# A change to a kernel

A Trainium2 kernel in Tile for eight cores. Each change is traced through the code before it is run; then its result is given, and at the end why.

## The inputs

From the reference program:

~~~python
kernel_name = 'mk_flamingo_gated_d1_seqx_r4_7771a1'
~~~

The reference program's inputs, by name, type and shape, before any split over the cores:

~~~text
x: bfloat16 [4, 1024, 256]
ctx_1024: bfloat16 [4, 154, 256]
g_xattn: bfloat16 [1]
g_ffn: bfloat16 [1]
L0_xattn_Wq: bfloat16 [256, 256]
L0_xattn_bq: bfloat16 [256]
L0_xattn_Wk: bfloat16 [256, 256]
L0_xattn_bk: bfloat16 [256]
L0_xattn_Wv: bfloat16 [256, 256]
L0_xattn_bv: bfloat16 [256]
L0_xattn_Wo: bfloat16 [256, 256]
L0_xattn_bo: bfloat16 [256]
L0_ffn_w_fc: bfloat16 [1024, 256]
L0_ffn_b_fc: bfloat16 [1024]
L0_ffn_w_proj: bfloat16 [256, 1024]
L0_ffn_b_proj: bfloat16 [256]
~~~

## The kernel

This version passes the check below.

~~~python
import contextlib
import ml_dtypes
import numpy as np
import concourse.bass as bass
import concourse.tile as tile
from concourse import mybir
from concourse.libnrt import PhysicalAddress, get_dma_mask_from_physical, logical_to_physical_core_id
ALL = ("core_a", "core_b", "hbm")
AB = ("core_a", "core_b")
GROUPS = [list(range(8))]
BF = mybir.dt.bfloat16
F32 = mybir.dt.float32
U16 = mybir.dt.uint16
U32 = mybir.dt.uint32
AF = mybir.ActivationFunctionType
OP = mybir.AluOpType
AX = mybir.AxisListType
B, S, D, H = 4, 1024, 256, 16
NK = 154
QR = NK // 2
NM = (S - NK) // 2
M0 = 128 - QR
FF = 1024
NEG = -1e10
TINY = float(2.0 ** -126)
ORDER = """
qb0 vPe x12 qb1 W11 qk0 x13 x11 qk2 rd0 qk3 rd2 qk4 rd3 qk1 rd4 kq6_0 bn2 kq6_1 rd1 ex6_0 ag2 kq0_0 vv2 bn1
ex6_1 rs2 ag1 qk5 vv1 kq0_1 ex0_0 nm2 rs1 rd5 bn3 y2 kq12_1 ag3 ex0_1 vv3 nm1 kq12_0 xr2 rs3 ex12_1 fs0 xe2
ex12_0 xc2 nm3 xa2:POOL y1 av fe0:DVE y3 xr1 tgl xt2 xe1 ps ri ob xr3 ot xe3 fs1 pe:ACT aT xc3 xv2:ACT xc1 wp
xa3:POOL xa1:DVE fe1:ACT F2_0 x10 bn0 F2_1 G2_0 ag0 vv0 xt3 rs0 R2_0 G2_1 xt1 xv3:DVE xv1:ACT e2_0 nm0 W8 F3_0
c2_0 R2_1 y0 A2_0:POOL F1_0 xr0 G3_0 e2_1 c2_1 xe0 F1_1 xc0 R3_0 G1_0 xa0:POOL T2_0 R1_0 A2_1:POOL G1_1 xt0
F3_1 e3_0 xv0:ACT c3_0 e1_0 V2_0:ACT c1_0 R1_1 F0_1 A1_0:POOL G3_1 e1_1 T2_1 c1_1 R3_1 G0_1 A3_0:POOL F0_0
V2_1:ACT e3_1 R0_1 T1_0 A1_1:POOL G0_0 S2_0 V1_0:DVE T3_0 R0_0 S1_0 V3_0:ACT c3_1 e0_1 e0_0 T1_1 A3_1:DVE S2_1
V1_1:ACT c0_0 c0_1 A0_0:POOL A0_1:DVE T3_1 S1_1 O2 V3_1:ACT T0_1 O1 T0_0 V0_1:ACT S3_0 V0_0:DVE S3_1 S0_0 O3
S0_1 O0
"""
SENT = (2, 1, 3, 0)
def input_shard_spec():
    return {
        "x": (AB, None, None),
        "ctx_1024": (AB, None, None),
        "L0_ffn_w_fc": (ALL, None),
        "L0_ffn_w_proj": (None, ALL),
    }
def _consts():
    eye = np.eye(128, dtype=np.float32)
    z = np.zeros((128, 120), np.float32)
    z[np.arange(128), 56 + np.arange(128) // 16] = 1.0
    toe = np.zeros((128, NK + QR), np.float32)
    u = np.arange(NK + QR)[None, :]
    q = np.arange(128)[:, None]
    toe[(u - QR) > q] = NEG
    return eye, z, toe
def kernel(tc: tile.TileContext, ins: dict, outs: list) -> None:
    nc = tc.nc
    out = outs[0]
    eye, z, toe = _consts()
    c0 = nc.inline_tensor(np.concatenate([eye, z], 1).astype(ml_dtypes.bfloat16), name="c_eye_z")
    c1 = nc.inline_tensor(toe[:QR].astype(ml_dtypes.bfloat16), name="c_toe")
    es = contextlib.ExitStack()
    with es:
        es.enter_context(tc.manual_schedule(engines={
            mybir.EngineType.PE, mybir.EngineType.DVE, mybir.EngineType.Activation, mybir.EngineType.Pool}))
        sb = es.enter_context(tc.sbuf_pool(name="sb", bufs=1))
        wk = es.enter_context(tc.sbuf_pool(name="wk", bufs=4))
        ph = es.enter_context(tc.psum_pool(name="ph", bufs=3))
        pt = es.enter_context(tc.psum_pool(name="pt", bufs=2))
        px = es.enter_context(tc.psum_pool(name="px", bufs=1))
        pf = es.enter_context(tc.psum_pool(name="pf", bufs=2))
        def hbank():
            return ph.tile([128, 512], F32, name="hbank", tag="hbank")
        def tbank():
            return pt.tile([128, 1024], BF, name="tbank", tag="tbank")
        def fbank():
            return pf.tile([128, 512], F32, name="fbank", tag="fbank")
        ones = sb.tile([128, 128], BF, name="ones")
        nc.vector.memset(ones[:], 1.0)
        mhalf = sb.tile([128, 4], F32, name="mhalf")
        nc.vector.memset(mhalf[:], -0.5)
        fb = px.tile([128, 128], F32, name="fillb", tag="fillb")
        def fill(lhsT, rhs, n):
            for _ in range(n):
                nc.tensor.matmul(fb[0:lhsT.shape[1], 0:rhs.shape[1]], lhsT=lhsT, rhs=rhs, start=True, stop=True)
        par_sp = nc.sync.partition_id() % 2
        ctx = sb.tile([QR, 2, D], BF, name="ctx")
        nc.scalar.dma_start(out=ctx[:], in_=ins["ctx_1024"][0].rearrange("(t p) d -> p t d", p=QR))
        wsh = sb.tile([128, 512], BF, name="wsh")
        nc.scalar.dma_start(out=wsh[:, 0:256], in_=ins["L0_ffn_w_fc"][:, :])
        nc.scalar.dma_start(out=wsh[:, 256:512].rearrange("p (h k) -> p h k", h=2),
                            in_=ins["L0_ffn_w_proj"][:, :].rearrange("(h p) k -> p h k", p=128))
        def wload(name, eng):
            t = sb.tile([128, 2, D], BF, name="w_" + name)
            eng.dma_start(out=t[:], in_=ins[name][:, :].rearrange("(t p) n -> p t n", p=128))
            return t
        xt = sb.tile([128, 4, D], BF, name="xt")
        xin = ins["x"][0]
        nc.sync.dma_start(out=xt[0:QR, 0, :], in_=xin[bass.ds(par_sp * QR + 2 * NM, QR), :])
        nc.sync.dma_start(out=xt[QR:128, 0, :], in_=xin[bass.ds(par_sp * NM, M0), :])
        cz = sb.tile([128, 248], BF, name="cz")
        nc.scalar.dma_start(out=cz[:], in_=c0[:])
        wkk = wload("L0_xattn_Wk", nc.scalar)
        wo = wload("L0_xattn_Wo", nc.scalar)
        wq = wload("L0_xattn_Wq", nc.sync)
        nc.sync.dma_start(out=xt[:, 1:4, :],
                          in_=xin[bass.ds(par_sp * NM + M0, 384), :].rearrange("(p t) d -> p t d", t=3))
        maskb = sb.tile([QR, NK], BF, name="maskb")
        nc.sync.dma_start(out=maskb[:], in_=c1[:, bass.ds(QR - par_sp * QR, NK)])
        warm = sb.tile([128, 1], F32, name="warm")
        nc.scalar.activation(out=warm[:], in_=mhalf[:, 0:1], func=AF.Tanh)
        g2 = sb.tile([128, 2], BF, name="g2")
        brow = sb.tile([1, 4, D], BF, name="brow")
        auxF = sb.tile([128, FF], BF, name="auxF")
        auxP = sb.tile([128, D], BF, name="auxP")
        nc.vector.memset(auxF[:], 0.0)
        nc.vector.memset(auxP[:], 0.0)
        nc.gpsimd.dma_start(out=brow[:, 2, :], in_=ins["L0_xattn_bv"][:].unsqueeze(0))
        wv = wload("L0_xattn_Wv", nc.gpsimd)
        for i, n in ((1, "L0_xattn_bk"), (0, "L0_xattn_bq"), (3, "L0_xattn_bo")):
            nc.gpsimd.dma_start(out=brow[:, i, :], in_=ins[n][:].unsqueeze(0))
        nc.gpsimd.dma_start(out=g2[:, 0:1], in_=ins["g_xattn"][:].unsqueeze(0).to_broadcast([128, 1]))
        nc.sync.dma_start(out=g2[:, 1:2], in_=ins["g_ffn"][:].unsqueeze(0).to_broadcast([128, 1]))
        nc.sync.dma_start(out=auxF[16:17, :], in_=ins["L0_ffn_b_fc"][:].unsqueeze(0))
        nc.sync.dma_start(out=auxP[64:65, :], in_=ins["L0_ffn_b_proj"][:].unsqueeze(0))
        ident = cz[:, 0:128]
        def Z(c, n):
            return cz[:, 128 + 56 - c:128 + 56 - c + n]
        txa = sb.tile([128, 4, 384], BF, name="txa")
        cha = sb.tile([128, 4, 128], BF, name="cha")
        nc.vector.memset(txa[:, :, 256:384], 0.0)
        nc.vector.memset(txa[:, :, 272:273], 1.0)
        nc.vector.memset(cha[:], 0.0)
        nc.vector.memset(cha[:, :, 64:65], 1.0)
        tx = [txa[:, t, :] for t in range(4)]
        ch = [cha[:, t, :] for t in range(4)]
        fill(ones[:], ones[:], 19)
        tg = sb.tile([128, 2], F32, name="tg")
        vP = sb.tile([QR, 2, H, 17], BF, name="vP")
        nc.vector.memset(vP[:, :, :, 16:17], 1.0)
        ys = [sb.tile([128, D], F32, name="y%d" % t) for t in range(4)]
        onek = sb.tile([1, NK], BF, name="onek")
        nc.vector.memset(onek[:], 1.0)
        x1 = sb.tile([128, 4, D], F32, name="x1")
        mv = sb.tile([128, 5, 2], F32, name="mv")
        st = sb.tile([128, 5, 6], F32, name="st")
        ve = sb.tile([128, 5], F32, name="ve")
        rs = sb.tile([128, 5], F32, name="rs")
        nmu = sb.tile([128, 5], F32, name="nmu")
        def bn(i):
            nc.vector.bn_stats(out=st[:, i, :], in_=x1[:, i, :])
        def ag(i):
            nc.vector.bn_aggr(out=mv[:, i, :], in_=st[:, i, :])
        def vv(i):
            nc.vector.tensor_scalar(out=ve[:, i:i + 1], in0=mv[:, i, 1:2], scalar1=1e-5, scalar2=None, op0=OP.add)
        def rstd(i):
            nc.gpsimd.tensor_tensor(out=rs[:, i:i + 1], in0=ve[:, i:i + 1], in1=mhalf[:, 0:1], op=OP.pow)
        def negmu(i):
            nc.vector.scalar_tensor_tensor(out=nmu[:, i:i + 1], in0=mv[:, i, 0:1], scalar=-1.0,
                                           in1=rs[:, i:i + 1], op0=OP.mult, op1=OP.mult)
        def norm(i, dst, src):
            nc.scalar.activation(out=dst, in_=src, func=AF.Identity, scale=rs[:, i:i + 1], bias=nmu[:, i:i + 1])
        def pnorm(i):
            negmu(i)
            norm(i, ys[i][:], x1[:, i, :])
        csp = fbank()
        for kk in range(2):
            for t in range(2):
                nc.tensor.matmul(csp[:, kk:kk + 1], lhsT=ctx[:, t, 128 * kk:128 * kk + 128],
                                 rhs=ones[0:QR, 0:1], start=(t == 0), stop=(t == 1))
        cmT = sb.tile([128, 2], BF, name="cmT")
        nc.vector.tensor_scalar(out=cmT[:], in0=csp[:, 0:2], scalar1=1.0 / NK, scalar2=None, op0=OP.mult)
        fill(ones[:], ones[:], 18)
        ctxTp = tbank()
        for kk in range(2):
            for t in range(2):
                nc.tensor.transpose(ctxTp[:, 256 * kk + 128 * t:256 * kk + 128 * t + QR],
                                    ctx[:, t, 128 * kk:128 * kk + 128], ident[0:QR, 0:QR])
        ctxT = sb.tile([128, 2, NK], BF, name="ctxT")
        nc.scalar.copy(out=ctxT[:].rearrange("p k (t j) -> p k t j", t=2),
                       in_=ctxTp[:, 0:512].rearrange("p (k t j) -> p k t j", k=2, t=2)[:, :, :, 0:QR])
        vmp = fbank()
        for m in range(2):
            nc.tensor.matmul(vmp[:, m:m + 1], lhsT=brow[:, 2, 128 * m:128 * m + 128], rhs=ones[0:1, 0:1],
                             start=True, stop=False)
            for kk in range(2):
                nc.tensor.matmul(vmp[:, m:m + 1], lhsT=wv[:, kk, 128 * m:128 * m + 128], rhs=cmT[:, kk:kk + 1],
                                 start=False, stop=(kk == 1))
        wam = sb.tile([128, 16], BF, name="wam")
        w3 = wsh[:].rearrange("p (b k) -> p b k", k=32)
        wc = sb.tile([128, 16], BF, name="wc")
        we = sb.tile([128, 16], BF, name="we")
        wt = sb.tile([128, 512], BF, name="wt")
        wt3 = wt[:].rearrange("p (b k) -> p b k", k=32)
        wqz = sb.tile([128, 512], BF, name="wqz")
        xn = sb.tile([128, D], BF, name="xn")
        vmB = sb.tile([128, 2, 128], BF, name="vmB")
        nc.vector.tensor_reduce(out=wam[:], in_=w3, axis=AX.X, op=OP.max, apply_absolute_value=True)
        nc.vector.bn_stats(out=st[:, 4, :], in_=xt[:, 0, :])
        nc.vector.tensor_scalar(out=we[:].bitcast(U16), in0=wam[:].bitcast(U16), scalar1=0x7F80,
                                scalar2=None, op0=OP.bitwise_and)
        nc.vector.bn_aggr(out=mv[:, 4, :], in_=st[:, 4, :])
        nc.vector.tensor_scalar(out=wc[:], in0=we[:], scalar1=TINY, scalar2=24.0, op0=OP.max, op1=OP.mult)
        nc.vector.tensor_scalar(out=ve[:, 4:5], in0=mv[:, 4, 1:2], scalar1=1e-5, scalar2=None, op0=OP.add)
        wcb = wc[:].unsqueeze(2).to_broadcast([128, 16, 32])
        nc.vector.tensor_tensor(out=wt3, in0=w3, in1=wcb, op=OP.add)
        rstd(4)
        negmu(4)
        norm(4, xn[:], xt[:, 0, :])
        nc.vector.tensor_copy(out=vmB[:], in_=vmp[:, 0:2].unsqueeze(2).to_broadcast([128, 2, 128]))
        nc.vector.tensor_tensor(out=wqz[:].rearrange("p (b k) -> p b k", k=32), in0=wt3, in1=wcb, op=OP.subtract)
        nc.scalar.activation(out=tg[:, 0:1], in_=g2[:, 0:1], func=AF.Tanh)
        vp = hbank()
        for t in range(2):
            nc.tensor.matmul(vp[0:QR, D * t:D * t + D], lhsT=ones[0:1, 0:QR], rhs=brow[:, 2, :],
                             start=(t == 0), stop=False)
        for t in range(2):
            for kk in range(2):
                nc.tensor.matmul(vp[0:QR, D * t:D * t + D], lhsT=ctxT[:, kk, QR * t:QR * t + QR],
                                 rhs=wv[:, kk, :], start=False, stop=(t + kk == 2))
        kp = fbank()
        for m in range(2):
            nc.tensor.matmul(kp[:, m * NK:m * NK + NK], lhsT=brow[:, 1, 128 * m:128 * m + 128],
                             rhs=onek[:], start=(m == 0), stop=False)
        for m in range(2):
            for kk in range(2):
                nc.tensor.matmul(kp[:, m * NK:m * NK + NK], lhsT=wkk[:, kk, 128 * m:128 * m + 128],
                                 rhs=ctxT[:, kk, :], start=False, stop=(m + kk == 2))
        kT = sb.tile([128, 2, NK], BF, name="kT")
        nc.scalar.copy(out=kT[:].rearrange("p m j -> p (m j)"), in_=kp[:, 0:2 * NK])
        cp = fbank()
        nc.tensor.matmul(cp[:, 0:256], lhsT=ones[0:1, 0:128], rhs=brow[:, 3, :], start=True, stop=False)
        qp = hbank()
        for m in range(2):
            nc.tensor.matmul(qp[:, m * QR:m * QR + QR], lhsT=brow[:, 0, 128 * m:128 * m + 128],
                             rhs=ones[0:1, 0:QR], start=(m == 0), stop=False)
        for kk in range(2):
            nc.tensor.matmul(cp[:, 0:256], lhsT=vmB[:, kk, :], rhs=wo[:, kk, :], start=False, stop=(kk == 1))
        xnTp = tbank()
        for kk in range(2):
            nc.tensor.transpose(xnTp[:, 128 * kk:128 * kk + QR], xn[0:QR, 128 * kk:128 * kk + 128],
                                ident[0:QR, 0:QR])
        xnT = sb.tile([128, 2, QR], BF, name="xnT")
        nc.scalar.copy(out=xnT[:], in_=xnTp[:, 0:256].rearrange("p (k j) -> p k j", k=2)[:, :, 0:QR])
        ctg = sb.tile([128, D], F32, name="ctg")
        nc.scalar.activation(out=ctg[:], in_=cp[:, 0:256], func=AF.Copy, scale=tg[:, 0:1])
        fill(ones[:], ones[:], 2)
        wtp = tbank()
        for i in range(4):
            nc.tensor.transpose(wtp[:, 128 * i:128 * i + 128], wqz[:, 128 * i:128 * i + 128], ident)
        wsend = sb.tile([128, 512], BF, name="wsend")
        nc.scalar.copy(out=wsend[:], in_=wtp[:, 0:512])
        wall = sb.tile([128, 8, 512], BF, name="wall")
        with tc.collective(replica_groups=GROUPS, shared_outs=[wall[:]], sems=1) as cc:
            inc = cc.remote_dma_broadcast_einops(wall[:], wsend[:], remote_sem=cc.sems[0],
                                                 repeat="R p f -> S p R f")
            cc.wait_inc(cc.sems[0], inc, acquire=[wall[:]])
        for m in range(2):
            for kk in range(2):
                nc.tensor.matmul(qp[:, m * QR:m * QR + QR], lhsT=wq[:, kk, 128 * m:128 * m + 128],
                                 rhs=xnT[:, kk, :], start=False, stop=(m + kk == 2))
        qbd = sb.tile([128, 2, 8, QR], BF, name="qbd")
        def qblock(m):
            nc.vector.tensor_tensor(
                out=qbd[:, m], in0=qp[:, m * QR:m * QR + QR].unsqueeze(1).to_broadcast([128, 8, QR]),
                in1=Z(0, 8).unsqueeze(2).to_broadcast([128, 8, QR]), op=OP.mult)
        rv = [sb.tile([128, 8, D], BF, name="rv%d" % t) for t in range(4)]
        for r in rv:
            nc.gpsimd.memset(r[:], 0.0)
        xqs = [sb.tile([128, 3, 128], BF, name="xq%d" % t) for t in range(4)]
        def expo(out_, amax):
            nc.vector.tensor_scalar(out=out_.bitcast(U32), in0=amax.bitcast(U32), scalar1=0x7F800000,
                                    scalar2=None, op0=OP.bitwise_and)
        def shift(out_, e, n):
            nc.vector.tensor_scalar(out=out_, in0=e.unsqueeze(2).to_broadcast([128, n, 2]),
                                    scalar1=TINY, scalar2=24.0, op0=OP.max, op1=OP.mult)
        amx = [sb.tile([128, 8], F32, name="amx%d" % t) for t in range(4)]
        ebx = [sb.tile([128, 8], F32, name="ebx%d" % t) for t in range(4)]
        def xred(t):
            nc.vector.tensor_reduce(out=amx[t][:], in_=ys[t][:].rearrange("p (b k) -> p b k", k=32),
                                    axis=AX.X, op=OP.max, apply_absolute_value=True)
        def xe(t):
            expo(ebx[t][:], amx[t][:])
        def xc(t):
            c3 = tx[t][:, 256:272].rearrange("p (b h) -> p b h", h=2)
            shift(c3, ebx[t][:], 8)
        def xa(t, eng):
            c3 = tx[t][:, 256:272].rearrange("p (b h) -> p b h", h=2)
            eng.tensor_tensor(out=tx[t][:, 0:256].rearrange("p (b k) -> p b k", k=32),
                              in0=ys[t][:].rearrange("p (b k) -> p b k", k=32),
                              in1=c3[:, :, 0:1].to_broadcast([128, 8, 32]), op=OP.add)
        xps = {}
        def copy(eng, out_, in_):
            if eng == "ACT":
                nc.scalar.copy(out=out_, in_=in_)
            else:
                nc.vector.tensor_copy(out=out_, in_=in_)
        def xtr(t):
            xp = xps[t] = tbank()
            for kk in range(3):
                nc.tensor.transpose(xp[:, 128 * kk:128 * kk + 128], tx[t][:, 128 * kk:128 * kk + 128], ident)
        def xv(t, eng):
            copy(eng, xqs[t][:].rearrange("p a b -> p (a b)"), xps[t][:, 0:384])
        negm = sb.tile([QR, H], BF, name="negm")
        pT = sb.tile([QR, 2, H, QR], BF, name="pT")
        rds = {}
        def qk(g):
            lp = hbank()
            hs = list(range(3 * g, min(3 * g + 3, H)))
            n = len(hs)
            reg = lp[0:QR, 0:n * NK].rearrange("p (h k) -> p h k", k=NK)
            rds[g] = (reg, hs[0], n)
            nc.tensor.matmul(reg, lhsT=ident[0:QR, 0:QR],
                             rhs=maskb[:].unsqueeze(1).to_broadcast([QR, n, NK]), start=True, stop=False)
            for i, h in enumerate(hs):
                nc.tensor.matmul(lp[0:QR, i * NK:(i + 1) * NK], lhsT=qbd[:, h // 8, h % 8, :],
                                 rhs=kT[:, h // 8, :], start=False, stop=(i == n - 1))
        def rd(g):
            reg, h0, n = rds[g]
            nc.vector.tensor_reduce(out=negm[:, h0:h0 + n], in_=reg, axis=AX.X, op=OP.max, negate=True)
        lts = {}
        def kq(h0, n, t):
            lt = lts[h0, t] = hbank()
            reg = lt[0:QR, 0:n * QR].rearrange("p (h k) -> p h k", k=QR)
            nc.tensor.matmul(reg, lhsT=maskb[:, QR * t:QR * t + QR],
                             rhs=ident[0:QR, 0:QR].unsqueeze(1).to_broadcast([QR, n, QR]),
                             start=True, stop=False)
            for a, b_ in ((h0, min(8, h0 + n)), (max(8, h0), h0 + n)):
                if a < b_:
                    nc.tensor.matmul(lt[0:QR, (a - h0) * QR:(b_ - h0) * QR],
                                     lhsT=kT[:, a // 8, QR * t:QR * t + QR],
                                     rhs=qbd[:, a // 8, a % 8:a % 8 + b_ - a, :], start=False, stop=False)
            for i in range(n):
                nc.tensor.matmul(lt[0:QR, i * QR:(i + 1) * QR],
                                 lhsT=negm[:, h0 + i:h0 + i + 1].to_broadcast([QR, QR]),
                                 rhs=ident[0:QR, 0:QR], start=False, stop=(i == n - 1))
        def ex(h0, n, t):
            nc.scalar.activation(out=pT[:, t, h0:h0 + n, :].rearrange("p h q -> p (h q)"),
                                 in_=lts[h0, t][0:QR, 0:n * QR], func=AF.Exp, scale=0.25)
        sps = {}
        def fsums(half):
            sp = sps[half] = fbank()
            for kk in range(2):
                nc.tensor.matmul(sp[0:16, :], lhsT=Z(8 * kk, 16),
                                 rhs=wall[:, 4 * half:4 * half + 4, 128 * kk:128 * kk + 128],
                                 start=(kk == 0), stop=(kk == 1))
        def negcopy(eng, out_, in_):
            if eng == "ACT":
                nc.scalar.activation(out=out_, in_=in_, func=AF.Copy, scale=-1.0)
            else:
                nc.vector.tensor_scalar(out=out_, in0=in_, scalar1=-1.0, scalar2=None, op0=OP.mult)
        def warmup(n):
            fill(ones[:], ones[:], n)
        def psums():
            sp = sps["p"] = fbank()
            for j in range(8):
                nc.tensor.matmul(sp[0:64, 0:256], lhsT=Z(8 * j, 64), rhs=wall[:, j, 256:512],
                                 start=(j == 0), stop=(j == 7))
        aT = sb.tile([128, 2, 128], BF, name="aT")
        nc.gpsimd.tensor_copy(out=aT[:, :, QR:128], in_=vmB[:, :, QR:128])
        att = {}
        rinv = sb.tile([QR, H], F32, name="rinv")
        ob = sb.tile([QR, H, 16], BF, name="ob")
        obf = ob[:].rearrange("p h d -> p (h d)")
        def av():
            op_ = fbank()
            att["op"] = op_[0:QR, 0:17 * H].rearrange("p (h d) -> p h d", d=17)
            for h in range(H):
                for t in range(2):
                    nc.tensor.matmul(op_[0:QR, 17 * h:17 * h + 17], lhsT=pT[:, t, h, :], rhs=vP[:, t, h, :],
                                     start=(t == 0), stop=(t == 1))
        def ri():
            nc.vector.reciprocal(out=rinv[:], in_=att["op"][:, :, 16])
        def obm():
            nc.vector.tensor_tensor(out=ob[:], in0=att["op"][:, :, 0:16],
                                    in1=rinv[:].unsqueeze(2).to_broadcast([QR, H, 16]), op=OP.mult)
        def otr():
            oTp = att["oT"] = tbank()
            for kk in range(2):
                nc.tensor.transpose(oTp[:, 128 * kk:128 * kk + QR], obf[:, 128 * kk:128 * kk + 128],
                                    ident[0:QR, 0:QR])
        def aTc():
            nc.vector.tensor_copy(out=aT[:, :, 0:QR],
                                  in_=att["oT"][:, 0:256].rearrange("p (k j) -> p k j", k=2)[:, :, 0:QR])
        def wom():
            wop = att["wo"] = fbank()
            nc.tensor.matmul(wop[:, 0:256], lhsT=ones[0:1, 0:128], rhs=brow[:, 3, :], start=True, stop=False)
            for kk in range(2):
                nc.tensor.matmul(wop[:, 0:256], lhsT=aT[:, kk, :], rhs=wo[:, kk, :], start=False, stop=(kk == 1))
        def gate(t, src):
            nc.vector.scalar_tensor_tensor(out=x1[:, t, :], in0=src[:, 0:256], scalar=tg[:, 0:1], in1=xt[:, t, :],
                                           op0=OP.mult, op1=OP.add)
        def plus(t):
            nc.gpsimd.tensor_tensor(out=x1[:, t, :], in0=xt[:, t, :], in1=ctg[:], op=OP.add)
        def vPe():
            nc.scalar.copy(out=vP[:, :, :, 0:16], in_=vp[0:QR, :].rearrange("p (t h d) -> p t h d", t=2, d=16))
        def tgl():
            nc.scalar.activation(out=tg[:, 1:2], in_=g2[:, 1:2], func=AF.Tanh)
            nc.scalar.activation(out=warm[:], in_=mhalf[:, 0:1], func=AF.Gelu)
        hfs = [sb.tile([128, 2, 512], F32, name="hf%d" % t) for t in range(4)]
        ths = [sb.tile([128, 2, 512], BF, name="th%d" % t) for t in range(4)]
        hqs = [sb.tile([128, 9, 128], BF, name="hq%d" % t) for t in range(4)]
        hps = {}
        def fc1(t, half):
            xq = xqs[t]
            hp = hps[t, half] = hbank()
            for kk in range(2):
                nc.tensor.matmul(hp[:], lhsT=xq[:, kk, :],
                                 rhs=wall[:, 4 * half:4 * half + 4, 128 * kk:128 * kk + 128],
                                 start=(kk == 0), stop=False)
            nc.tensor.matmul(hp[:], lhsT=xq[:, 2, :], rhs=auxF[:, 512 * half:512 * half + 512],
                             start=False, stop=True)
        def gelu(t, half):
            nc.scalar.activation(out=hfs[t][:, half, :], in_=hps[t, half][:], func=AF.Gelu)
        amh = [sb.tile([128, 2, 16], F32, name="amh%d" % t) for t in range(4)]
        def hred(t, half):
            nc.vector.tensor_reduce(out=amh[t][:, half, :], in_=hfs[t][:, half, :].rearrange("p (b k) -> p b k", k=32),
                                    axis=AX.X, op=OP.max, apply_absolute_value=True)
        ebh = [sb.tile([128, 2, 16], F32, name="ebh%d" % t) for t in range(4)]
        def he(t, half):
            expo(ebh[t][:, half, :], amh[t][:, half, :])
        def hc(t, half):
            shift(ch[t][:, 32 * half:32 * half + 32].rearrange("p (b h) -> p b h", h=2), ebh[t][:, half, :], 16)
        def hadd(t, half, eng):
            cb = ch[t][:, 32 * half:32 * half + 32].rearrange("p (b h) -> p b h", h=2)[:, :, 0:1]
            eng.tensor_tensor(out=ths[t][:, half, :].rearrange("p (b k) -> p b k", k=32),
                              in0=hfs[t][:, half, :].rearrange("p (b k) -> p b k", k=32),
                              in1=cb.to_broadcast([128, 16, 32]), op=OP.add)
        tps = {}
        def htr(t, half):
            tp = tps[t, half] = tbank()
            for j in range(4):
                nc.tensor.transpose(tp[:, 128 * j:128 * j + 128], ths[t][:, half, 128 * j:128 * j + 128], ident)
            if half:
                nc.tensor.transpose(tp[:, 512:640], ch[t], ident)
        def hv(t, half, eng):
            n = 640 if half else 512
            copy(eng, hqs[t][:].rearrange("p a b -> p (a b)")[:, 512 * half:512 * half + n],
                 tps[t, half][:, 0:n])
        fps = {}
        def fc2(t, half):
            hq = hqs[t]
            if half == 0:
                fps[t] = fbank()
            fp = fps[t]
            for j in range(4 * half, 4 * half + 4):
                nc.tensor.matmul(fp[:, 0:256], lhsT=hq[:, j, :], rhs=wall[:, j, 256:512],
                                 start=(j == 0), stop=False)
            if half:
                nc.tensor.matmul(fp[:, 0:256], lhsT=hq[:, 8, :], rhs=auxP[:], start=False, stop=True)
        obs = [sb.tile([128, D], BF, name="ob%d" % t) for t in range(4)]
        def final(t):
            nc.vector.scalar_tensor_tensor(out=obs[t][:], in0=fps[t][:, 0:256], scalar=tg[:, 1:2], in1=x1[:, t, :],
                                           op0=OP.mult, op1=OP.add)
        def receivers():
            for arm in tc.SwitchCoreId([mybir.EngineType.Pool], n=512):
                rank = arm.logical % 8
                phys = [logical_to_physical_core_id(arm.logical - rank + r, arm.node_id_4, trn_type="TRN2")
                        for r in range(8)]
                assert phys[rank] == arm.pa.phys, (phys, arm)
                dst = PhysicalAddress.from_phys(phys[0])
                masks = [get_dma_mask_from_physical(p, phys[0]) for p in phys]
                for i, t in enumerate(SENT):
                    cc.remote_dma(rv[t][:, rank, :], obs[t][:], remote_sem=cc.sems[i], pid=dst.pnc,
                                  routing_id=arm.pa.rid, dma_engine_mask=masks[rank])
                if rank == 0:
                    for i, t in enumerate(SENT):
                        cc.wait_inc(cc.sems[i], sum(m.bit_count() for m in masks), acquire=[rv[t][:]])
        def store(t):
            r4 = rv[t][:].rearrange("q (b p) d -> q p b d", p=2)
            om = out[:, 0:2 * NM, :].rearrange("b (p r) d -> r p b d", p=2)
            oa = out[:, 2 * NM:S, :].rearrange("b (p r) d -> r p b d", p=2)
            for p in range(2):
                if t == 0:
                    nc.sync.dma_start(out=oa[:, p], in_=r4[0:QR, p])
                    nc.sync.dma_start(out=om[0:M0, p], in_=r4[QR:128, p])
                else:
                    nc.sync.dma_start(out=om[M0:NM, p].rearrange("(q t) b d -> t q b d", t=3)[t - 1], in_=r4[:, p])
        tasks = {"vPe": vPe, "tgl": tgl, "ps": psums, "av": av, "ri": ri, "ob": obm, "ot": otr, "aT": aTc, "wp": wom,
                 "x10": lambda: gate(0, att["wo"]), "x11": lambda: gate(1, cp),
                 "x12": lambda: plus(2), "x13": lambda: plus(3),
                 "pe": lambda e: negcopy(e, auxP[0:64, :], sps["p"][0:64, 0:256])}
        def task(name, eng, idx):
            if name in tasks:
                return tasks[name](eng) if name == "pe" else tasks[name]()
            veng = nc.gpsimd if eng == "POOL" else nc.vector
            kind, rest = name[:2], name[2:]
            if kind in ("kq", "ex"):
                h0, t = (int(v) for v in rest.split("_"))
                return (kq if kind == "kq" else ex)(h0, min(6, H - h0), t)
            if kind == "fe":
                i = int(rest)
                return negcopy(eng, auxF[0:16, 512 * i:512 * i + 512], sps[i][0:16, :])
            if kind in ("xa", "xv"):
                return xa(int(rest), veng) if kind == "xa" else xv(int(rest), eng)
            simple = {"qb": qblock, "qk": qk, "rd": rd, "bn": bn, "ag": ag, "vv": vv, "rs": rstd, "nm": negmu,
                      "xr": xred, "xe": xe, "xc": xc, "xt": xtr, "fs": fsums}
            if kind in simple:
                return simple[kind](int(rest))
            c, rest = name[0], name[1:]
            if c == "y":
                t = int(rest)
                return norm(t, ys[t][:], x1[:, t, :])
            if c == "O":
                return final(int(rest))
            if c == "W":
                return fill(ones[:], ones[:], int(rest))
            t, h = (int(v) for v in rest.split("_"))
            if c == "A":
                return hadd(t, h, veng)
            if c == "V":
                return hv(t, h, eng)
            return {"F": fc1, "G": gelu, "R": hred, "e": he, "c": hc, "T": htr, "S": fc2}[c](t, h)
        with tc.collective(replica_groups=GROUPS, shared_outs=[r[:] for r in rv], sems=4) as cc:
            for i, item in enumerate(ORDER.split()):
                name, _, eng = item.partition(":")
                task(name, eng, i)
            receivers()
            for t in SENT:
                store(t)
~~~

## The check

Each version is built for the chip and then run in the instruction-level simulator with its race detector on. The run must end, and the outputs must be finite and agree with the reference within bounds. A version can fail by a data race, a semaphore race, a deadlock, NaN or inf, wrong values, a read of memory that it has not written, or a refusal by the build. The simulator fills memory that was never written with NaN and refuses most reads of bytes that still belong to an earlier tile. Tile gives a tile its slot at its first write; tiles of one tag take their slots in the order in which the code first writes them, while other ready work may be reordered; a deadlock over slots is found when the kernel is built.

## Change 1, to the kernel above

~~~diff
--- before.py
+++ after.py
@@ -263,8 +263,6 @@
                 out=qbd[:, m], in0=qp[:, m * QR:m * QR + QR].unsqueeze(1).to_broadcast([128, 8, QR]),
                 in1=Z(0, 8).unsqueeze(2).to_broadcast([128, 8, QR]), op=OP.mult)
         rv = [sb.tile([128, 8, D], BF, name="rv%d" % t) for t in range(4)]
-        for r in rv:
-            nc.gpsimd.memset(r[:], 0.0)
         xqs = [sb.tile([128, 3, 128], BF, name="xq%d" % t) for t in range(4)]
         def expo(out_, amax):
             nc.vector.tensor_scalar(out=out_.bitcast(U32), in0=amax.bitcast(U32), scalar1=0x7F800000,
~~~

### Trace

1. One hunk. It removes the loop `for r in rv: nc.gpsimd.memset(r[:], 0.0)`. It touches the four SBUF tiles `rv0` to `rv3`, each [128, 8, 256] BF, from pool `sb` with bufs=1, and four Pool instructions. No PSUM bank, tag, shape or index changes, and no printed wait or increment is edited.

2. Who else names `rv`? There are four places: `shared_outs=[r[:] for r in rv]` on the second collective; `cc.remote_dma(rv[t][:, rank, :], obs[t][:], ...)`; `cc.wait_inc(cc.sems[i], ..., acquire=[rv[t][:]])`; and `store(t)`, which reads `r4 = rv[t][:].rearrange("q (b p) d -> q p b d", p=2)`. Before the change the memset was the only local compute write to these tiles.

3. Is the tile still usable by the builder without a local write? `wall` is a comparison: it is only listed in `shared_outs=[wall[:]]`, filled by `remote_dma_broadcast_einops` and acquired. So a tile whose declared writer is a collective has a form in this kernel. `rv` is listed in the same way before `store` reads it. Nothing printed shows a refusal, though how the builder counts a `shared_outs` entry is not spelled out.

4. Space: sizes are unchanged, 8 x 256 x 2 = 4096 bytes per partition per tile, so no sum is needed.

5. Rank 0, first trip: t = SENT[0] = 2, semaphore 0. Each rank r sends `obs[2]` ([128, 256]) into slot r of the destination, with `dst = PhysicalAddress.from_phys(phys[0])`. Ranks 0 to 7 fill `rv[2][:, 0]` to `rv[2][:, 7]`, all 8 x 256 columns on 128 partitions. The wait total is `sum(m.bit_count() for m in masks)`, over all eight senders. A middle trip, t = 3 on semaphore 2, and the last, t = 0 on semaphore 3, have the same shape. On rank 0 every byte is overwritten before the acquired wait, so the zeros were not needed there.

6. Ranks 1 to 7: does anything write their `rv`? The destination `pid=dst.pnc` is derived from `phys[0]` in every arm, so no sender targets rank 1 or above. The wait stands under `if rank == 0:`, so those ranks neither receive nor wait. The tile named in their `remote_dma` is an address on rank 0, not a local write. Their `rv` bytes therefore have no writer at all after the change.

7. Do those ranks read it? `for t in SENT: store(t)` stands outside `SwitchCoreId` and outside any rank test. On rank 5, t = 2, p = 0, the sync queue issues `out=om[M0:NM, 0]...[1], in_=r4[:, 0]`, which reads 128 partitions x 4 x 256 elements from `rv[2]`. For t = 0 it issues two DMAs per p, over partitions 0 to 76 and 77 to 127. Over all t and p, the whole of `rv0` to `rv3` is moved to `out`. Before the change these were zeros; now they are fill bytes.

8. What do the bytes hold? Pool `sb` has bufs=1 and each name `rv%d` is distinct, so no earlier tile of that tag can own them. The memory is never written, and the simulator fills it with NaN. The DMA copies that NaN into `out` on ranks 1 to 7. Does any arithmetic hide it? `store` is a plain copy, so nothing does.

9. Could only rank 0's `out` be compared? The lines that gather outputs are not printed. If only rank 0 is looked at and transfers are unchecked, the values would agree. Yet the NaN still travels through a DMA into an output buffer on seven cores, which the check counts when outputs must be finite.

10. Ordering left by the removal: could the memset have been the order between tile readiness and remote arrivals? Entry to the collective with `shared_outs` still declares the buffers, and without the memset there is one fewer local write to race with a remote one. No new race appears. Pool's neighbours, `aT` tail copy and `rstd` tasks, use other tiles.

11. Weighing: rank 0 stays right. Ranks 1 to 7 certainly read unwritten `rv` on every schedule and put NaN into `out`. The forecast is NaN appearing in an output, with a direct complaint about an unwritten read as the near alternative, and a pass only if those cores' outputs are ignored.

Verdict before the run: it produces NaN or inf (chance of passing: 17 in 100).

### Result

The version read memory that it had not written, or went out of bounds.

~~~text
concourse.bass_interp.WorkerFailure: Worker process crashed during simulation: 6 (exit code 1)
Worker 6 raised RuntimeError: Attempt to read data for sbuf tensor rv2_309 (id: 54) accessed memory that's uninitialized
~~~

## Why change 1 failed

Another version passed the same check. Against the failing version:

~~~diff
--- before.py
+++ after.py
@@ -81,7 +81,8 @@
         def fill(lhsT, rhs, n):
             for _ in range(n):
                 nc.tensor.matmul(fb[0:lhsT.shape[1], 0:rhs.shape[1]], lhsT=lhsT, rhs=rhs, start=True, stop=True)
-        par_sp = nc.sync.partition_id() % 2
+        pid_sp = nc.sync.partition_id()
+        par_sp = pid_sp % 2
         ctx = sb.tile([QR, 2, D], BF, name="ctx")
         nc.scalar.dma_start(out=ctx[:], in_=ins["ctx_1024"][0].rearrange("(t p) d -> p t d", p=QR))
         wsh = sb.tile([128, 512], BF, name="wsh")
@@ -512,5 +513,6 @@
                 name, _, eng = item.partition(":")
                 task(name, eng, i)
             receivers()
-            for t in SENT:
-                store(t)
+            with tc.If(pid_sp == 0):
+                for t in SENT:
+                    store(t)
~~~

On ranks 1 to 7 nothing writes `rv` once the loop `nc.gpsimd.memset(r[:], 0.0)` is gone. Every `cc.remote_dma(rv[t][:, rank, :], ...)` goes to `dst = PhysicalAddress.from_phys(phys[0])`, so only rank 0's tiles are filled. `for t in SENT: store(t)` still runs on every rank.

`SENT[0]` is 2, so the first stores read `rv[2]`. Worker 6 stops there: the message names `rv2_309` as uninitialized. The wait is no obstacle: for a dependent after the join, the join pads the arms without `cc.wait_inc` up to the largest count, so the stores are released with no data delivered to those ranks.

The rule, that in the simulator a DMA store may not read unwritten SBUF, comes from the message. In the first kernel the memset protected the same stores, which then copied zeros.

The repair keeps `pid_sp` and places the stores under `tc.If(pid_sp == 0)`. That removes the read on the seven ranks, so it cures the fault; rank 0's eight slots are written by eight senders.

On a chip (not run) rank 0's result should be unaffected, while the other seven would store leftover SBUF bytes to their `out`. Whether anyone uses those outputs is not printed.

The trace in hindsight. The cause was reached, but the predicted symptom, NaN in an output, was not the one reported. Steps 6 and 7 decided it: no sender targets ranks 1 to 7, yet `store` runs there.

Step 8's "The DMA copies that NaN into `out`" and step 9's "the NaN still travels through a DMA" are false: the simulator refused the read of `rv2_309`. Step 11 repeats this as the first event and lists the refusal only as the alternative. Step 6's "neither receive nor wait" is false in its second half: the stores wait on a count that the join pads.

Step 9 left open whether only rank 0's output is compared; the refusal comes earlier, so that did not matter here.

To carry over. When an initial memset of a receive buffer is removed, check each core that is not a destination for reads of that buffer outside the rank test; a padded wait releases such a read but writes nothing.
